# A change to a kernel

A Trainium2 kernel in raw Bass. Each change is traced through the code before it is run; then its result is given, and at the end why.

## The inputs

From the reference program:

~~~python
kernel_name = 'mk_xattn_ffn_d1_seqx_r8_2c07eb'
~~~

The reference program's inputs, by name, type and shape:

~~~text
x: float32 [16, 56, 256]
ctx_512: float32 [16, 1500, 64]
L0_xattn_Wq: float32 [256, 256]
L0_xattn_Wkv_expand: float32 [512, 64]
L0_xattn_Wout: float32 [256, 256]
L0_ffn_w_gate: float32 [1024, 256]
L0_ffn_w_up: float32 [1024, 256]
L0_ffn_w_down: float32 [256, 1024]
~~~

## The kernel

This version passes the check below. Parts that the changes do not touch are left out, as marked.

~~~python
from contextlib import ExitStack
from concourse import mybir
F32, BF16, F16 = mybir.dt.float32, mybir.dt.bfloat16, mybir.dt.float16
ALU = mybir.AluOpType
ACT = mybir.ActivationFunctionType
AX_X = mybir.AxisListType.X
P = 128
EPS = 1e-5
NEG = -3.0e38
MAGIC = 1.5 * 2.0 ** 23
CODED = MAGIC + 0x4600
NT_SLOT0 = 8
GU0 = NT_SLOT0
# ... lines 14 to 42 stand in the diff
           ('gpsimd', 'gpsimd'), ('vector', 'vector')]
FINISHER = ['gpsimd', 'gpsimd', 'gpsimd', 'gpsimd', 'gpsimd', 'vector', 'vector']
def xattn_ffn(nc, x, ctx_512, wq, wkv, wout, w_gate, w_up, w_down, out):
    B, S, C = x.shape
    L = ctx_512.shape[2]
    I = w_gate.shape[0]
    HD = 16
    R = 3
    NB = 4
    NH = C // HD
    T = B * S
    NT = T // P
    HALVES = C // P
    NP = B // 2
    PJ = NP // 2
    Q = 64
    RH = Q // HD
    HV = HD + 1
    CT = 2 * 2 * S
    KT = PJ * 2 * S
# ... lines 63 to 67 left out
    WN = I * C
    WF = WN // P
    PIECE = 1024
    NPIECE = WF // PIECE
    SCALE = float(HD) ** -0.5
    assert T % P == 0 and S <= Q and HALVES == 2 and NG == 2 and KT <= 512 and NT == 7 and L == Q and NP == GU0
# ... lines 74 to 82 stand in the diff
    for t in range(NT):
# ... lines 84 to 96 stand in the diff
    with ExitStack() as ctx:
        def sb(name, shape, dt=F32):
            return ctx.enter_context(nc.sbuf_tensor(name, shape, dt))
        def sem(name):
            return ctx.enter_context(nc.semaphore(name))
        x_sb = sb("x_sb", [P, NT, C])
        ctx_sb = sb("ctx_sb", [2 * S, PJ, 2, L])
        wq_sb = sb("wq_sb", [P, HALVES, C])
        wkv_in_sb = sb("wkv_in_sb", [P, 4, L])
        wkv_sb = sb("wkv_sb", [P, 4, 2, L])
        wo_sb = sb("wo_sb", [P, HALVES, C])
        wf_sb = sb("wf_sb", [P, 3, WF])
        xn_sb = sb("xn_sb", [P, 4, C])
        xnT = sb("xnT", [P, HALVES, T])
        wqT = sb("wqT", [P, HALVES, C])
        woT = sb("woT", [P, HALVES, C])
        wkvT = sb("wkvT", [P, 2 * C])
        ctxT = sb("ctxT", [P, KT + Q - S])
        kT = sb("kT", [P, 2, HALVES, KT])
        k_wide = sb("k_wide", [P, 2, HALVES, RH, KT])
        qT = sb("qT", [P, HALVES, B, Q])
# ... lines 118 to 130 left out
        minus_half = sb("minus_half", [P, 2])
        minus_magic = sb("minus_magic", [P, 1])
        table_in, table_out = sb("table_in", [P, 1]), sb("table_out", [P, 1])
        mean_w = sb("mean_w", [P, P])
        stats = sb("stats", [P, 2 * NT, 6])
        mv = sb("mv", [P, 2 * NT, 2])
        veps = sb("veps", [P, 2 * NT])
        negm = sb("negm", [P, 2 * NT])
        rstd = sb("rstd", [P, 2 * NT])
# ... lines 140 to 159 left out
        MI = [ctx.enter_context(nc.psum_tensor(f"bank{i}", [P, 512], F32)) for i in range(NB)]
        x_in = [sem(f"x_in{i}") for i in range(len(X_PARTS))]
        ctx_in = sem("ctx_in")
        ctx2_in = sem("ctx2_in")
        wkv_in, wq_in, wo_in, wkv_ready = sem("wkv_in"), sem("wq_in"), sem("wo_in"), sem("wkv_ready")
        wf_in = [sem(f"wf_in{i}") for i in range(3)]
        wt_in = [sem(f"wt_in{i}") for i in range(3)]
        out_done = sem("out_done")
        const_ready = sem("const_ready")
        pads_ready = sem("pads_ready")
        max_ready, stats_ready = sem("max_ready"), sem("stats_ready")
        y_amax_ready, y_scale_ready = sem("y_amax_ready"), sem("y_scale_ready")
        h_amax_ready, h_scale_ready = sem("h_amax_ready"), sem("h_scale_ready")
# ... lines 173 to 178 stand in the diff
        scores_written, sub_ready = sem("scores_written"), sem("sub_ready")
        exp_ready, rden_ready = sem("exp_ready"), sem("rden_ready")
        veps_ready, negm_ready, rstd_ready = sem("veps_ready"), sem("negm_ready"), sem("rstd_ready")
        y_ready = sem("y_ready")
        yint_ready = sem("yint_ready")
        asum_ready = sem("asum_ready")
        w_inv_ready = sem("w_inv_ready")
        w_int_ready, tern_ready = sem("w_int_ready"), sem("tern_ready")
        gu_written, silu_ready, h_ready = sem("gu_written"), sem("silu_ready"), sem("h_ready")
        gu_scale_ready = sem("gu_scale_ready")
        table_in_ready = sem("table_in_ready")
        warm_ready = sem("warm_ready")
        o_ready = sem("o_ready")
        r_ready = sem("r_ready")
        hint_ready = {(e, c): sem(f"hint_{e}{c}") for e in ("gpsimd", "vector") for c in range(NG)}
# ... lines 194 to 196 left out
        def wait_read(eng, *jobs):
            for bank in range(NB):
                counts = [misc_no[j] // NB + 1 for j in jobs if misc_no[j] % NB == bank]
                if counts:
                    eng.wait_ge(misc_read[bank], max(counts))
        def misc_read_at(job):
            return misc_read[misc_no[job] % NB], misc_no[job] // NB + 1
# ... lines 204 to 207 left out
        CONSTS = ["ident", "minus_half", "head_mask", "sel", "causal", "ident_h"]
        def const(eng, name):
            eng.wait_ge(const_ready, CONSTS.index(name) + 1)
        def x_part(t):
            return next(i for i, (a, b) in enumerate(X_PARTS) if a <= t < b)
        def widen(eng, ops, slot, engine):
            for c, hf, g in WIDENINGS.get((slot, engine), []):
                j0, j1 = KEY_GROUPS[c][g]
# ... lines 216 to 222 stand in the diff
        x_v = x.rearrange("b s c -> (b s) c").rearrange("(t p) c -> p t c", p=P)
        out_v = out.rearrange("b s c -> (b s) c").rearrange("(t p) c -> p t c", p=P)
        def round_h(eng, ops, engine, t, c):
            if ROUNDER[t][c] != engine:
                return
            eng.wait_ge(r_ready, t + 1)
            if t >= 2:
                eng.wait_ge(misc_written, misc_no[("ht", t - 2)] + 1)
            ops.tensor_scalar(h_int[:, t % 2, c, :], h_sb[:, t % 3, GC * c:GC * c + GC], r_tok[:, 1, t:t + 1], CODED,
# ... lines 232 to 238 stand in the diff
            elif kind == "ctx":
                c, par = divmod(i, 2)
# ... lines 241 to 246 stand in the diff
                eng.dma_start(wq_sb[:, :, :], wq.rearrange("(o p) c -> p o c", p=P)).then_inc(wq_in, 16)
            elif kind == "wo":
                eng.dma_start(wo_sb[:, :, :], wout.rearrange("(o p) c -> p o c", p=P)).then_inc(wo_in, 16)
            else:
                w = (w_gate, w_up, w_down)[i]
                eng.dma_start(wf_sb[:, i, :].rearrange("p (a c) -> p a c", c=w.shape[1]),
                              w.rearrange("(a p) c -> p a c", p=P)).then_inc(wf_in[i], 16)
        def read_misc(eng, copy, job):
            n = misc_no[job]
            kind, i = job[0], job[1]
            bank = MI[n % NB]
            eng.wait_ge(misc_written, n + 1)
            if kind == "wkvT":
                last = copy(wkvT[:, :], bank[:, :])
# ... lines 261 to 275 stand in the diff
                    last = copy(v_wide[:, VB * i:VB * i + VB, :, HV * par:HV * par + HD],
                                bank[:, :].rearrange("p (b h d) -> p b h d", b=VB, d=HD),
                                scale=parity_mask[:, par:par + 1])
            elif kind == "mean":
                last = copy(w_scale[:, i:i + 1], bank[:, 0:1], bias=EPS)
            elif kind == "tr":
                if i >= 2:
                    eng.wait_ge(misc_written, misc_no[("pv", i - 2)] + 1)
                n0 = 4 * 2 * S * job[2]
                last = copy(pT[:, i % 2, n0:n0 + 4 * 2 * S].rearrange("p (m b q) -> p m b q", m=4, b=2),
                            bank[:, :].rearrange("p (m b q) -> p m b q", m=4, b=2)[:, :, :, 0:S])
            elif kind == "aT":
                last = copy(attnT[:, :, 2 * S * i:2 * S * i + 2 * S].rearrange("p i (b q) -> p i b q", b=2),
                            bank[:, 0:C].rearrange("p (i b q) -> p i b q", i=HALVES, b=2)[:, :, :, 0:S])
            elif kind == "xqT":
                codes = bank[:, :].bitcast(F16)[:, 0:C].rearrange("p (i o) -> p i o", i=HALVES)
                last = copy(xqT[:, i, :, :], codes, scale=256.0, bias=-1536.0)
            elif kind == "ht":
                if i >= 2:
                    eng.wait_ge(misc_written, misc_no[("dn", i - 2)] + 1)
                last = copy(hT[:, i % 2, :, :], bank[:, :].bitcast(F16).rearrange("p (c q) -> p c q", c=NC8),
                            scale=256.0, bias=-1536.0)
            last.then_inc(misc_read[n % NB], 1)
        def read_misc_jobs(eng, copy, engine, s):
            for job in misc[s]:
                if reader(job) == engine:
                    read_misc(eng, copy, job)
# ... lines 303 to 316 left out
        def _(pool):
# ... lines 318 to 322 left out
            own = sem("pool_chain")
# ... lines 324 to 336 left out
            done(nc.gpsimd.tensor_tensor(head_mask[:, 0:RH], head_mask[:, 0:RH], head_mask[:, RH:2 * RH], ALU.add))
# ... lines 338 to 341 left out
            link(nc.gpsimd.affine_select(out=causal[0:Q, :], in_=causal[0:Q, :], compare_op=ALU.is_ge, fill=NEG,
                                         base=0, pattern=[[-1, S]], channel_multiplier=1))
            done(nc.gpsimd.affine_select(out=causal[Q:, :], in_=causal[Q:, :], compare_op=ALU.is_ge, fill=NEG,
                                         base=0, pattern=[[-1, S]], channel_multiplier=1))
# ... lines 346 to 382 stand in the diff
                if s in OP_AT:
                    moments_to_factors(NT + OP_AT[s])
            def second_rstd(s):
                if s in OP_AT:
                    power(NT + OP_AT[s])
            def second_layer_norm(s):
                if s in OP_AT:
                    t = OP_AT[s]
# ... lines 391 to 393 left out
                    normalise(NT + t, t, y_sb[:, t % 2, :], yn_ready)
            def round_tokens(s):
                if s in AMAX_AT:
                    t = AMAX_AT[s]
                    pool.wait_ge(y_ready, t + 1)
                    if t >= 2:
                        pool.wait_ge(misc_written, misc_no[("xqT", t - 2)] + 1)
                    nc.gpsimd.tensor_scalar(y_int[:, t % 2, :], y_sb[:, t % 2, :], r_tok[:, 0, t:t + 1], CODED,
                                            ALU.mult, ALU.add).then_inc(yint_ready, 1)
            def round_weights(s):
                for i in range(3 * NPIECE):
                    if s == ROUND_SLOTS[i]:
# ... lines 406 to 408 left out
                        nc.gpsimd.tensor_scalar(piece, piece, w_inv[:, w:w + 1], MAGIC, ALU.mult,
                                                ALU.add).then_inc(w_int_ready, 1)
# ... lines 411 to 414 left out
            def add_residual(s):
                t = s - DN0
                if 0 <= t < NT and FINISHER[t] != "vector":
                    wait_read(pool, ("dn", t))
                    nc.gpsimd.tensor_tensor(o_sb[:, t, :], o_sb[:, t, :], x_sb[:, t, :],
                                            ALU.add).then_inc(o_ready, 1)
# ... lines 421 to 437 left out
        def _(act):
            def load_tables(function):
                nc.scalar.activation(table_out[:, :], table_in[:, :], function)
            for name in ACT_LOADS:
                if name == "tables":
                    act.wait_ge(table_in_ready, 1)
                    load_tables(ACT.Exp)
                else:
# ... lines 446 to 452 stand in the diff
                    act.wait_ge(sub_ready, u + 1)
                    nc.scalar.activation(probs[:, u % R, :, 0:S], probs[:, u % R, :, 0:S],
                                         ACT.Exp).then_inc(exp_ready, 1)
# ... lines 456 to 466 stand in the diff
                    read_misc(act, copy, ("tr", u, 0))
                    read_misc(act, copy, ("tr", u, 1))
            def sum_magnitudes(s):
                if s in ABS_SLOTS:
                    w = ABS_SLOTS.index(s)
# ... lines 472 to 474 left out
            def ternary_signs(s):
                for i in range(3 * NPIECE):
                    if s == SIGN_SLOTS[i]:
# ... lines 478 to 482 left out
            def silu_gate(s, c):
                t = s - GU0
                if 0 <= t < NT:
# ... lines 486 to 490 left out
                    nc.scalar.activation(g_sb[:, t % 2, GC * c:GC * c + GC], SC[:, j % 4, :], ACT.Silu,
                                         scale=s_out[:, 0, t:t + 1]).then_inc(silu_ready, 1)
            def read_gated(s):
                if 0 <= s - HT0 < NT:
                    read_misc(act, copy, ("ht", s - HT0))
            def scale_down_product(s):
                t = s - DN0
                if 0 <= t < NT and FINISHER[t] != "vector":
                    n = misc_no[("dn", t)]
                    act.wait_ge(misc_written, n + 1)
                    act.wait_ge(dn_scale_ready, t + 1)
# ... lines 502 to 519 stand in the diff
        @block.vector
        def _(dve):
            def copy(dst, src, scale=None, bias=None):
                if bias is not None:
                    return nc.vector.tensor_scalar(dst, src, 1.0, bias, ALU.mult, ALU.add)
                if scale is not None:
                    return nc.vector.tensor_scalar(dst, src, scale, 1.0, ALU.mult, ALU.mult)
                return nc.vector.tensor_copy(dst, src)
            nc.vector.memset(table_in[:, :], 0.0).then_inc(table_in_ready, 1)
            nc.vector.memset(warm[:, :], 0.0).then_inc(warm_ready, 1)
            for par in range(2):
                for half in range(2):
                    rows = slice(Q * half, Q * half + Q)
# ... lines 533 to 535 left out
            nc.vector.memset(qT[:, :, :, S:], 0.0)
            nc.vector.memset(ctxT[:, KT:], 0.0)
            nc.vector.memset(pT[:, :, NH // 2 * 2 * S:], 1.0)
            nc.vector.memset(probs[:, :, :, S:], 0.0).then_inc(pads_ready, 1)
            def ln1_moments(first, last):
                for t in range(first, last):
                    dve.wait_ge(x_in[x_part(t)], 16)
                    nc.vector.bn_stats(stats[:, t, :], x_sb[:, t, :]).then_inc(stats_ready, 1)
                for t in range(first, last):
                    dve.wait_ge(stats_ready, t + 1)
                    nc.vector.bn_aggr(mv[:, t, :], stats[:, t, :]).then_inc(mv_ready, 1)
# ... lines 547 to 563 stand in the diff
                u = s
                if u < NP:
                    dve.wait_ge(scores_written, u + 1)
                    nc.vector.tensor_reduce(mx[:, u % R, :].rearrange("p (r h) -> p r h", r=2), scores_of(u), axis=AX_X,
                                            op=ALU.max).then_inc(max_ready, 1)
            def subtract_maxima(s):
                u = s
                if u < NP:
                    dve.wait_ge(max_ready, u + 1)
                    if u >= R:
                        dve.wait_ge(misc_written, misc_no[("tr", u - R, 1)] + 1)
                    nc.vector.tensor_tensor(probs[:, u % R, :, 0:S].rearrange("p (r h) k -> p r h k", r=2),
                                            scores_of(u),
# ... lines 577 to 584 stand in the diff
                    dve.wait_ge(misc_written, n + 1)
                    nc.vector.reciprocal(rden[:, u % 2, :, None], sums[:, :, HD:HV]).then_inc(rden_ready, 1)
                    dve.wait_ge(rden_ready, u + 1)
                    if u >= 2:
                        dve.wait_ge(misc_written, misc_no[("aT", u - 2)] + 1)
                    nc.vector.tensor_tensor(attn[:, u % 2, :].rearrange("p (h d) -> p h d", h=NH), sums[:, :, 0:HD],
# ... lines 591 to 599 stand in the diff
                if s in OP_AT:
                    t = OP_AT[s]
                    n = misc_no[("op", t)]
                    dve.wait_ge(misc_written, n + 1)
                    nc.vector.tensor_tensor(x_sb[:, t, :], MI[n % NB][:, 0:C], x_sb[:, t, :],
                                            ALU.add).then_inc(misc_read[n % NB], 1)
            def second_stats(s):
                if s in OP_AT:
                    t = OP_AT[s]
                    wait_read(dve, ("op", t))
                    nc.vector.bn_stats(stats[:, NT + t, :], x_sb[:, t, :]).then_inc(stats_ready, 1)
            def second_moments(s):
                if s in OP_AT:
                    t = OP_AT[s]
                    dve.wait_ge(stats_ready, NT + t + 1)
                    nc.vector.bn_aggr(mv[:, NT + t, :], stats[:, NT + t, :]).then_inc(mv_ready, 1)
# ... lines 616 to 621 left out
            def token_scales(s):
                if s in AMAX_AT:
                    t = AMAX_AT[s]
                    dve.wait_ge(y_amax_ready, t + 1)
                    nc.vector.tensor_scalar(s_tok[:, 0, t:t + 1], amax[:, 0, t:t + 1], 1.0 / 127.0, EPS,
                                            ALU.mult, ALU.add).then_inc(y_scale_ready, 1)
# ... lines 628 to 632 left out
            def gate_up_scales(s):
                if s in AMAX_AT:
# ... lines 635 to 637 left out
                    nc.vector.tensor_tensor(s_out[:, 0:2, t], w_scale[:, 0:2], s_tok[:, 0, t:t + 1].to_broadcast([P, 2]),
                                            ALU.mult).then_inc(gu_scale_ready, 1)
# ... lines 640 to 644 left out
            def gate_times_up(s, c):
                t = s - GU0
                if 0 <= t < NT:
# ... lines 648 to 653 left out
                    nc.vector.scalar_tensor_tensor(h_sb[:, t % 3, cols], SC[:, j % 4, :], s_out[:, 1, t:t + 1],
                                                   g_sb[:, t % 2, cols], ALU.mult, ALU.mult).then_inc(h_ready, 1)
# ... lines 656 to 661 left out
            def gated_scales(s):
                t = s - GU0
                if 0 <= t < NT:
                    dve.wait_ge(h_amax_ready, t + 1)
                    nc.vector.tensor_scalar(s_tok[:, 1, t:t + 1], amax[:, 1, t:t + 1], 1.0 / 127.0, EPS,
                                            ALU.mult, ALU.add).then_inc(h_scale_ready, 1)
            def invert_gated_scales(s):
                t = s - GU0
                if 0 <= t < NT:
# ... lines 671 to 673 left out
                    nc.vector.tensor_tensor(s_out[:, 2, t:t + 1], s_tok[:, 1, t:t + 1], w_scale[:, 2:3],
                                            ALU.mult).then_inc(dn_scale_ready, 1)
# ... lines 676 to 679 left out
            def add_down_product(s):
                t = s - DN0
                if 0 <= t < NT:
                    if FINISHER[t] != "vector":
                        return
                    n = misc_no[("dn", t)]
                    dve.wait_ge(misc_written, n + 1)
                    dve.wait_ge(dn_scale_ready, t + 1)
# ... lines 688 to 694 stand in the diff
                read_misc_banks(s)
                first_moments(s)
                token_scales(s)
                invert_token_scales(s)
                add_attention(s)
                second_stats(s)
                gate_up_scales(s)
                second_moments(s)
# ... lines 703 to 709 stand in the diff
                second_stats(s)
                gate_up_scales(s)
# ... lines 712 to 717 stand in the diff
                gated_scales(s)
                invert_gated_scales(s)
                round_gated(s, 0)
# ... lines 721 to 723 left out
        def _(pe):
            def mm(*a, **k):
                return nc.tensor.matmul(*a, **k)
            def take_bank(job):
                n = misc_no[job]
# ... lines 729 to 731 left out
            def write_values(i):
                jobs = [("v", i), ("v", i + 2)]
                assert misc_no[jobs[1]] == misc_no[jobs[0]] + 1
                wait_read(pe, ("wkvT", 0), ("ctxT", 0))
                pe.wait_ge(pads_ready, 1)
                both = [take_bank(job) for job in jobs]
                wv = wkvT[:, C:2 * C].rearrange("l (h e d) -> l e h d", e=2, d=HD)
                for b in range(VB):
                    c0 = S * (VB * i + b)
                    for half in range(2):
                        rows = slice(Q * half, Q * half + Q)
                        for par in range(2):
                            last = mm(both[half][Q * par:Q * par + Q, P * b:P * b + P], ctxT[rows, c0:c0 + Q],
                                      wv[rows, par, :, :], start=True, stop=True)
                            if b == VB - 1 and par == 1:
                                last.then_inc(misc_written, 1)
            def write_misc(job):
                kind, i = job[0], job[1]
# ... lines 750 to 753 left out
                bank = take_bank(job)
                if kind == "wkvT":
                    const(pe, "ident")
                    pe.wait_ge(wkv_ready, 1)
                    for o in range(4):
                        last = nc.tensor.transpose(bank[:, P * o:P * o + P],
                                                   wkv_sb[:, o, :, :].rearrange("p e l -> p (e l)"), ident[:, :])
                elif kind == "ctxT":
                    pe.wait_ge(ctx_in, 32)
                    pe.wait_ge(ctx2_in, 32)
                    for j in range(PJ):
# ... lines 765 to 774 stand in the diff
                    for a in range(HALVES):
                        for o in range(HALVES):
# ... lines 777 to 793 stand in the diff
                    last = mm(bank[:, 0:1], mean_w[:, :], asum[:, i:i + 1], start=True, stop=True)
                elif kind == "xqT":
                    pe.wait_ge(yint_ready, i + 1)
                    const(pe, "ident_h")
                    codes = y_int[:, i % 2, :].bitcast(F16)
                    for a in range(HALVES):
                        last = nc.tensor.transpose(bank[:, :].bitcast(F16)[:, P * a:P * a + P],
                                                   codes[:, 2 * P * a:2 * P * a + 2 * P:2], ident_h[:, :])
                last.then_inc(misc_written, 1)
            def scores(s):
                u = s
                if u >= NP:
                    return
                c, j = divmod(u, PJ)
                b = 2 * (u % 2)
                if u >= 2:
                    pe.wait_ge(sub_ready, u - 1)
# ... lines 811 to 818 stand in the diff
                for r in range(2):
                    rows = slice(Q * r, Q * r + Q)
                    for par in range(2):
                        out_ = SC[Q * par:Q * par + Q, b + r, 0:2 * CT].rearrange("p (h k) -> p h k", k=S)
                        mm(out_, sel[rows, :], causal[rows, None, :].to_broadcast([Q, 2 * RH, S]), start=True, stop=False)
                for hf in range(HALVES):
                    for r in range(2):
                        rows = slice(Q * r, Q * r + Q)
                        for par in range(2):
                            c0 = S * (2 * j + par)
                            out_ = SC[Q * par:Q * par + Q, b + r, CT * hf:CT * hf + CT]
                            last = mm(out_.rearrange("p (h k) -> p h k", k=S), qT[rows, hf, 2 * u + par, :],
                                      k_wide[rows, c, hf, :, c0:c0 + S], start=False, stop=(hf == HALVES - 1))
                last.then_inc(scores_written, 1)
            def transpose_probabilities(s):
                u = s - 1
                if 0 <= u < NP:
                    pe.wait_ge(exp_ready, u + 1)
                    for r in range(2):
                        bank = take_bank(("tr", u, r))
# ... lines 839 to 843 left out
                        last.then_inc(misc_written, 1)
            def products_with_v(s):
                u = s - 1
                if 0 <= u < NP:
                    bank = take_bank(("pv", u))
                    wait_read(pe, ("tr", u, 0), ("tr", u, 1), ("v", u // 2))
                    for m in range(NH // 2):
                        r, hf, e = m // 4, m % 4 // 2, m % 2
                        jp = 4 * hf + 2 * r + e
                        for par in range(2):
                            c0 = 2 * S * m + S * par
# ... lines 855 to 862 stand in the diff
                    for a in range(HALVES):
                        last = nc.tensor.transpose(bank[:, P * a:P * a + P], attn[:, u % 2, P * a:P * a + P], ident[:, :])
                    last.then_inc(misc_written, 1)
            def gate_up(s, c):
                t = s - GU0
                if 0 <= t < NT:
                    for w in range(2):
                        j = 4 * t + 2 * c + w
                        if j == 0:
                            pe.wait_ge(sub_ready, NP)
# ... lines 873 to 893 left out
            def output_projection(s):
                if s in OP_AT:
                    t = OP_AT[s]
                    need = (P * (t + 1) - 1) // (2 * S)
                    bank = take_bank(("op", t))
                    wait_read(pe, ("woT", 0), *[("aT", u) for u in range(need + 1)])
# ... lines 900 to 902 left out
                    last.then_inc(misc_written, 1)
            def transpose_gated(s):
                t = s - HT0
                if 0 <= t < NT:
# ... lines 907 to 914 left out
                    last.then_inc(misc_written, 1)
            def down_projection(s):
                t = s - DN0
                if 0 <= t < NT:
                    bank = take_bank(("dn", t))
# ... lines 920 to 922 left out
                    for c in range(NC8):
                        last = mm(bank[:, 0:C], hT[:, t % 2, c, :], wdT[:, :, c, :],
                                  start=(c == 0), stop=(c == NC8 - 1))
# ... lines 926 to 943 stand in the diff
_INS = ["x", "ctx_512", "L0_xattn_Wq", "L0_xattn_Wkv_expand", "L0_xattn_Wout",
        "L0_ffn_w_gate", "L0_ffn_w_up", "L0_ffn_w_down"]
_OUTS = [((16, 56, 256), "float32")]
# ... lines 947 to 963 left out
~~~

## The check

Each version is built for the chip and then run in the instruction-level simulator with its race detector on. The run must end, and the outputs must be finite and agree with the reference within bounds. A version can fail by a data race, a semaphore race, a deadlock, NaN or inf, wrong values, a read of memory that it has not written, or a refusal by the build. The simulator fills memory that was never written with NaN and refuses most reads of bytes that still belong to an earlier tile.

## Change 1, to the kernel above

~~~diff
--- before.py
+++ after.py
@@ -14,29 +14,33 @@
 HT0 = GU0 + 2
 DN0 = HT0 + 1
 OP_SLOTS = [3, 4, 5, 6, 7, 8, 9]
-AMAX_SLOTS = [4, 5, 6, 7, 8, 9, 10]
-XQ_SLOTS = [5, 6, 7, 8, 9, 10, 11]
-LN1_SLOTS = [0, 0, 1]
-ABS_SLOTS = [0, 1, 2]
-MEAN_SLOTS = [1, 2, 3]
-ROUND_SLOTS = [2, 2, 3, 4, 4, 5]
-SIGN_SLOTS = [3, 3, 4, 5, 5, 6]
+AMAX_SLOTS = [4, 5, 6, 7, 8, 10, 11]
+XQ_SLOTS = [5, 6, 7, 8, 10, 12, 13]
+LN1_SLOTS = {-1: [2], 0: [3], 1: [4], 2: [5], 3: [6]}
+ABS_SLOTS = [1, 2, 3]
+MEAN_SLOTS = [2, 3, 4]
+ROUND_SLOTS = [3, 3, 4, 4, 5, 5]
+SIGN_SLOTS = [4, 4, 5, 5, 6, 6]
 WARM_PRODUCTS = 9
 WARM_MORE = {('wkvT', 0): 3, ('ctxT', 0): 2}
 X_PARTS = [(0, 2), (2, 4), (4, 7)]
 SYNC_LOADS = ['x0', 'ctx0', 'ctx1', 'x1', 'x2', 'f0', 'wo0', 'f1', 'f2']
-ACT_LOADS = ['wkv0', 'wq0', 'ctx2', 'ctx3', 'tables']
-MISC_JOBS = {-1: [('wkvT', 0), ('ctxT', 0), ('wqT', 0), ('k', 0, 0), ('k', 0, 1), ('xT', 0), ('xT', 1), ('q', 0)],
-             0: [('v', 0), ('v', 2), ('xT', 2), ('xT', 3), ('q', 1)],
-             1: [('k', 1, 0), ('k', 1, 1), ('xT', 4), ('xT', 5), ('woT', 0)],
-             2: [('v', 1), ('v', 3), ('q', 2)],
-             3: [('xT', 6)],
-             4: [('q', 3)]}
-VECTOR_READS = [('ctxT', 0), ('xT', 1), ('k', 0, 1), ('woT', 0)]
+ACT_LOADS = ['wkv0', 'wq0', 'ctx2', 'ctx3', 'tables', 'twice']
+K_FIRST, K_REST, K_ALL = (0, 1), (1, 4), (0, 4)
+MISC_JOBS = {-1: [('wkvT', 0), ('ctxT', 0), ('wqT', 0), ('k', 0, K_FIRST, (0, 1)), ('xT', 0), ('q', 0, 1)],
+             0: [('k', 0, K_REST, (0,)), ('k', 0, K_REST, (1,)), ('xT', 1), ('v', 0), ('v', 2), ('q', 1, 2)],
+             1: [('xT', 2), ('xT', 3), ('q', 2, 4)],
+             2: [('k', 1, K_ALL, (0,)), ('k', 1, K_ALL, (1,)), ('v', 1), ('v', 3)],
+             3: [('woT', 0), ('xT', 4), ('xT', 5), ('q', 4, 6)],
+             4: [('xT', 6)],
+             5: [('q', 6, 8)]}
+VECTOR_READS = [('ctxT', 0), ('xT', 1), ('k', 0, K_REST, (1,)), ('woT', 0)]
+EXP_BEHIND = {0: 6}
 KEY_GROUPS = [[(0, 1), (1, 2), (2, 4)], [(0, 2), (2, 4)]]
-WIDENINGS = {(-1, 'vector'): [(0, 0, 0), (0, 1, 0)],
-             (-1, 'gpsimd'): [(0, 0, 1), (0, 1, 1)],
-             (0, 'gpsimd'): [(0, 0, 2), (0, 1, 2)],
+WIDENINGS = {(-1, 'vector'): [(0, 0, 0)],
+             (-1, 'gpsimd'): [(0, 1, 0)],
+             (0, 'gpsimd'): [(0, 0, 1), (0, 1, 1)],
+             (1, 'gpsimd'): [(0, 0, 2), (0, 1, 2)],
              (2, 'gpsimd'): [(1, 0, 0), (1, 1, 0)],
              (3, 'gpsimd'): [(1, 0, 1), (1, 1, 1)]}
 ROUNDER = [('gpsimd', 'gpsimd'), ('gpsimd', 'gpsimd'), ('gpsimd', 'gpsimd'), ('gpsimd', 'gpsimd'), ('gpsimd', 'gpsimd'),
@@ -74,9 +78,13 @@
     SLOTS = DN0 + NT
     OP_AT = {s: t for t, s in enumerate(OP_SLOTS)}
     AMAX_AT = {s: t for t, s in enumerate(AMAX_SLOTS)}
-    for slots in (OP_SLOTS, AMAX_SLOTS, LN1_SLOTS, ABS_SLOTS, MEAN_SLOTS, ROUND_SLOTS, SIGN_SLOTS):
+    for slots in (OP_SLOTS, AMAX_SLOTS, ABS_SLOTS, MEAN_SLOTS, ROUND_SLOTS, SIGN_SLOTS):
         assert slots == sorted(slots)
-    assert len(OP_AT) == len(AMAX_AT) == NT and LN1_SLOTS[-1] < OP_SLOTS[0]
+    assert len(OP_AT) == len(AMAX_AT) == NT
+    DV = 2
+    assert [t for s in sorted(LN1_SLOTS) for t in LN1_SLOTS[s]] == list(range(DV, NT)) and max(LN1_SLOTS) <= OP_SLOTS[0]
+    K_JOBS = [job for s in sorted(MISC_JOBS) for job in MISC_JOBS[s] if job[0] == "k"]
+    Q_JOBS = [job for s in sorted(MISC_JOBS) for job in MISC_JOBS[s] if job[0] == "q"]
     misc = {s: list(MISC_JOBS.get(s, [])) for s in range(-1, SLOTS)}
     for w in range(3):
         misc[MEAN_SLOTS[w]] += [("mean", w)]
@@ -84,13 +92,14 @@
         misc[XQ_SLOTS[t]] += [("xqT", t)]
     misc_no = {job: n for n, job in enumerate(misc[-1])}
     for s in range(SLOTS):
-        at_jobs = [("aT", s - 2)] if 0 <= s - 2 < NP else []
+        at_jobs = [("aT", s - 2)] if 0 <= s - 2 < NP - 1 else []
         tr_jobs = [("tr", s - 1, 0), ("tr", s - 1, 1)] if 0 <= s - 1 < NP else []
         op_jobs = [("op", OP_AT[s])] if s in OP_AT else []
         pv_jobs = [("pv", s - 1)] if 0 <= s - 1 < NP else []
         ht_jobs = [("ht", s - HT0)] if 0 <= s - HT0 < NT else []
         dn_jobs = [("dn", s - DN0)] if 0 <= s - DN0 < NT else []
-        for job in at_jobs + tr_jobs + misc[s] + op_jobs + pv_jobs + ht_jobs + dn_jobs:
+        at_last = [("aT", NP - 1)] if s == NP else []
+        for job in at_jobs + tr_jobs + misc[s] + op_jobs + pv_jobs + at_last + ht_jobs + dn_jobs:
             misc_no[job] = len(misc_no)
     def reader(job):
         return "vector" if job in VECTOR_READS else "scalar"
@@ -173,6 +182,7 @@
         dn_scale_ready = sem("dn_scale_ready")
         mv_ready = sem("mv_ready")
         xn_ready, yn_ready = sem("xn_ready"), sem("yn_ready")
+        veps_first, rstd_first, xn_first = sem("veps_first"), sem("rstd_first"), sem("xn_first")
         kw_ready = [[sem(f"kw_ready{c}{g}") for g in range(len(KEY_GROUPS[c]))] for c in range(2)]
         misc_written = sem("misc_written")
         misc_read = [sem(f"misc_read{i}") for i in range(NB)]
@@ -216,7 +226,7 @@
                 cols = slice(2 * S * j0, 2 * S * j1)
                 n = 2 * S * (j1 - j0)
                 const(eng, "head_mask")
-                wait_read(eng, ("k", c, hf))
+                wait_read(eng, *[job for job in K_JOBS if job[1] == c and job[2][0] <= j0 < job[2][1] and hf in job[3]])
                 ops.tensor_tensor(k_wide[:, c, hf, :, cols], kT[:, c, hf, None, cols].to_broadcast([P, RH, n]),
                                   head_mask[:, 0:RH, None].to_broadcast([P, RH, n]),
                                   ALU.mult).then_inc(kw_ready[c][g], 1)
@@ -232,7 +242,7 @@
                               ALU.mult, ALU.add).then_inc(hint_ready[engine, c], 1)
         block = ctx.enter_context(nc.Block())
         def load(eng, name):
-            kind, i = name[:-1], int(name[-1])
+            kind, i = (name[:-1], int(name[-1])) if name[-1].isdigit() else (name, 0)
             if kind == "x":
                 a, b = X_PARTS[i]
                 eng.dma_start(x_sb[:, a:b, :], x_v[:, a:b, :]).then_inc(x_in[i], 16)
@@ -241,6 +251,10 @@
                 b0 = 2 * PJ * c + par
                 eng.dma_start(ctx_sb[S * par:S * par + S, :, c, :],
                               ctx_512[b0:2 * PJ * (c + 1):2, 0:S, :].rearrange("b k l -> k b l")).then_inc((ctx_in, ctx2_in)[c], 16)
+            elif kind == "twice":
+                eng.wait_ge(wkv_in, 16)
+                nc.scalar.activation(wkv_sb[:, :, :, :], wkv_in_sb[:, :, None, :].to_broadcast([P, 4, 2, L]),
+                                     ACT.Copy).then_inc(wkv_ready, 1)
             elif kind == "wkv":
                 eng.dma_start(wkv_in_sb[:, :, :], wkv.rearrange("(o p) c -> p o c", p=P)).then_inc(wkv_in, 16)
             elif kind == "wq":
@@ -261,15 +275,19 @@
             elif kind == "ctxT":
                 last = copy(ctxT[:, 0:KT], bank[:, 0:KT])
             elif kind == "k":
-                last = copy(kT[:, i, job[2], :], bank[:, 0:KT])
+                (j0, j1), hfs = job[2:]
+                n = 2 * S * (j1 - j0)
+                last = copy(kT[:, i, hfs[0]:hfs[-1] + 1, 2 * S * j0:2 * S * j1],
+                            bank[:, 0:len(hfs) * n].rearrange("p (i k) -> p i k", i=len(hfs)))
             elif kind in ("wqT", "woT"):
                 last = copy((wqT if kind == "wqT" else woT)[:, :, :],
                             bank[:, :].rearrange("p (i o) -> p i o", i=HALVES))
             elif kind == "xT":
                 last = copy(xnT[:, :, P * i:P * i + P], bank[:, 0:C].rearrange("p (i o) -> p i o", i=HALVES))
             elif kind == "q":
-                last = copy(qT[:, :, 4 * i:4 * i + 4, 0:S],
-                            bank[:, 0:2 * CT].rearrange("p (i b q) -> p i b q", i=HALVES, q=S), scale=SCALE)
+                p0, p1 = job[1:]
+                last = copy(qT[:, :, 2 * p0:2 * p1, 0:S],
+                            bank[:, 0:2 * CT * (p1 - p0) // 2].rearrange("p (i b q) -> p i b q", i=HALVES, q=S), scale=SCALE)
             elif kind == "v":
                 eng.wait_ge(pads_ready, 1)
                 for par in range(2):
@@ -346,37 +364,34 @@
             const(pool, "causal")
             link(nc.gpsimd.memset(ident_h[:, :], 0.0))
             done(diagonal(ident_h[:, :], 0, P))
-            def moments_to_factors(i, n=1):
-                pool.wait_ge(mv_ready, i + n)
-                nc.gpsimd.tensor_scalar(veps[:, i:i + n], mv[:, i:i + n, 1], 1.0, EPS,
-                                        ALU.mult, ALU.add).then_inc(veps_ready, n)
-                nc.gpsimd.tensor_scalar(negm[:, i:i + n], mv[:, i:i + n, 0], -1.0, 1.0,
-                                        ALU.mult, ALU.mult).then_inc(negm_ready, n)
-            def power(i, n=1):
-                pool.wait_ge(veps_ready, i + n)
-                nc.gpsimd.tensor_tensor(rstd[:, i:i + n], veps[:, i:i + n], minus_half[:, 0:n],
-                                        ALU.pow).then_inc(rstd_ready, n)
+            def moments_to_factors(i):
+                pool.wait_ge(mv_ready, i + 1)
+                nc.gpsimd.tensor_scalar(veps[:, i:i + 1], mv[:, i:i + 1, 1], 1.0, EPS,
+                                        ALU.mult, ALU.add).then_inc(veps_ready, 1)
+                nc.gpsimd.tensor_scalar(negm[:, i:i + 1], mv[:, i:i + 1, 0], -1.0, 1.0,
+                                        ALU.mult, ALU.mult).then_inc(negm_ready, 1)
+            def power(i):
+                pool.wait_ge(veps_ready, i + 1 - DV)
+                nc.gpsimd.tensor_tensor(rstd[:, i:i + 1], veps[:, i:i + 1], minus_half[:, 0:1],
+                                        ALU.pow).then_inc(rstd_ready, 1)
             def normalise(i, t, dst, ready):
-                pool.wait_ge(negm_ready, i + 1)
-                pool.wait_ge(rstd_ready, i + 1)
+                pool.wait_ge(negm_ready, i + 1 - DV)
+                pool.wait_ge(rstd_ready, i + 1 - DV)
                 nc.gpsimd.tensor_scalar(dst, x_sb[:, t, :], negm[:, i:i + 1], rstd[:, i:i + 1],
                                         ALU.add, ALU.mult).then_inc(ready, 1)
-            def ln1(t):
-                if t >= 4:
-                    pool.wait_ge(misc_written, misc_no[("xT", t - 4)] + 1)
-                normalise(t, t, xn_sb[:, t % 4, :], xn_ready)
-            for t in range(0, 4, 2):
-                moments_to_factors(t, 2)
-                power(t, 2)
-                ln1(t)
-                ln1(t + 1)
+            def first_layer_norm(s):
+                for t in LN1_SLOTS.get(s, []):
+                    moments_to_factors(t)
+                    power(t)
+                    if t >= 4:
+                        pool.wait_ge(misc_written, misc_no[("xT", t - 4)] + 1)
+                    normalise(t, t, xn_sb[:, t % 4, :], xn_ready)
+            for t in range(DV):
+                pool.wait_ge(veps_first, t + 1)
+                nc.gpsimd.tensor_tensor(rstd[:, t:t + 1], veps[:, t:t + 1], minus_half[:, 0:1],
+                                        ALU.pow).then_inc(rstd_first, 1)
+            first_layer_norm(-1)
             widen(pool, nc.gpsimd, -1, "gpsimd")
-            def first_layer_norm(s):
-                for i, at in enumerate(LN1_SLOTS):
-                    if s == at:
-                        moments_to_factors(4 + i)
-                        power(4 + i)
-                        ln1(4 + i)
             def widen_k(s):
                 widen(pool, nc.gpsimd, s, "gpsimd")
             def second_variance(s):
@@ -446,7 +461,9 @@
                     load(act, name)
             def copy(dst, src, scale=1.0, bias=0.0):
                 return nc.scalar.activation(dst, src, ACT.Copy, scale=scale, bias=bias)
-            read_misc_jobs(act, copy, "scalar", -1)
+            for job in misc[-1]:
+                if reader(job) == "scalar":
+                    read_misc(act, copy, job)
             def exponentials(s):
                 u = s
                 if 0 <= u < NP:
@@ -456,11 +473,13 @@
             def load_silu_tables(s):
                 if s == NP - 1:
                     load_tables(ACT.Silu)
-            def read_misc_banks(s):
-                read_misc_jobs(act, copy, "scalar", s)
-            def read_attention(s):
-                if 0 <= s - 2 < NP:
-                    read_misc(act, copy, ("aT", s - 2))
+            def read_misc_banks(s, first, last):
+                jobs = [job for job in misc[s] if reader(job) == "scalar"]
+                for job in jobs[first:last]:
+                    read_misc(act, copy, job)
+            def read_attention(u):
+                if 0 <= u < NP:
+                    read_misc(act, copy, ("aT", u))
             def read_probabilities(s):
                 u = s - 1
                 if 0 <= u < NP:
@@ -502,18 +521,22 @@
                     nc.scalar.activation(o_sb[:, t, :], MI[n % NB][:, 0:C], ACT.Copy,
                                          scale=s_out[:, 2, t:t + 1]).then_inc(misc_read[n % NB], 1)
             for s in range(NT_SLOT0):
-                read_attention(s)
+                read_attention(s - 2)
                 read_probabilities(s)
+                read_misc_banks(s, 0, EXP_BEHIND.get(s, 0))
                 exponentials(s)
-                read_misc_banks(s)
+                read_misc_banks(s, EXP_BEHIND.get(s, 0), None)
                 ternary_signs(s)
                 sum_magnitudes(s)
                 load_silu_tables(s)
             for s in range(NT_SLOT0, SLOTS):
-                read_attention(s)
+                if s == NT_SLOT0:
+                    read_attention(s - 2)
                 read_probabilities(s)
-                read_misc_banks(s)
+                read_misc_banks(s, 0, None)
                 silu_gate(s, 0)
+                if s == NT_SLOT0:
+                    read_attention(s - 1)
                 silu_gate(s, 1)
                 read_gated(s)
                 scale_down_product(s)
@@ -547,17 +570,22 @@
             def scores_of(u):
                 b = 2 * (u % 2)
                 return SC[:, b:b + 2, 0:2 * CT].rearrange("p r (h k) -> p r h k", k=S)
-            ln1_moments(0, 2)
-            dve.wait_ge(wkv_in, 16)
-            nc.vector.tensor_copy(wkv_sb[:, :, :, :],
-                                  wkv_in_sb[:, :, None, :].to_broadcast([P, 4, 2, L])).then_inc(wkv_ready, 1)
-            read_misc(dve, copy, ("ctxT", 0))
-            ln1_moments(2, 4)
-            nc.vector.memset(mean_w[:, :], 1.0 / WN).then_inc(pads_ready, 1)
+            for t in range(DV):
+                ln1_moments(t, t + 1)
+                dve.wait_ge(mv_ready, t + 1)
+                nc.vector.tensor_scalar(veps[:, t:t + 1], mv[:, t, 1:2], 1.0, EPS,
+                                        ALU.mult, ALU.add).then_inc(veps_first, 1)
+            for t in range(DV):
+                dve.wait_ge(rstd_first, t + 1)
+                nc.vector.tensor_scalar(xn_sb[:, t, :], x_sb[:, t, :], mv[:, t, 0:1], rstd[:, t:t + 1],
+                                        ALU.subtract, ALU.mult).then_inc(xn_first, 1)
             for job in misc[-1]:
-                if reader(job) == "vector" and job != ("ctxT", 0):
+                if reader(job) == "vector":
                     read_misc(dve, copy, job)
             widen(dve, nc.vector, -1, "vector")
+            nc.vector.memset(mean_w[:, :], 1.0 / WN).then_inc(pads_ready, 1)
+            for t in LN1_SLOTS[-1]:
+                ln1_moments(t, t + 1)
             def read_misc_banks(s):
                 read_misc_jobs(dve, copy, "vector", s)
             def score_maxima(s):
@@ -577,8 +605,7 @@
                                             mx[:, u % R, :].rearrange("p (r h) -> p r h", r=2)[:, :, :, None]
                                             .to_broadcast([P, 2, NH // 2, S]),
                                             ALU.subtract).then_inc(sub_ready, 1)
-            def divide_by_sums(s):
-                u = s - 2
+            def divide_by_sums(u):
                 if 0 <= u < NP:
                     n = misc_no[("pv", u)]
                     sums = MI[n % NB][:, 0:NH * HV].rearrange("p (h d) -> p h d", h=NH)
@@ -591,9 +618,8 @@
                                             rden[:, u % 2, :, None].to_broadcast([P, NH, HD]),
                                             ALU.mult).then_inc(misc_read[n % NB], 1)
             def first_moments(s):
-                for i, at in enumerate(LN1_SLOTS):
-                    if s == at:
-                        ln1_moments(4 + i, 5 + i)
+                for t in LN1_SLOTS.get(s, []):
+                    ln1_moments(t, t + 1)
             def widen_k(s):
                 widen(dve, nc.vector, s, "vector")
             def add_attention(s):
@@ -688,7 +714,7 @@
                     nc.vector.scalar_tensor_tensor(o_sb[:, t, :], MI[n % NB][:, 0:C], s_out[:, 2, t:t + 1],
                                                    x_sb[:, t, :], ALU.mult, ALU.add).then_inc(misc_read[n % NB], 1)
             for s in range(NT_SLOT0):
-                divide_by_sums(s)
+                divide_by_sums(s - 2)
                 score_maxima(s)
                 token_maxima(s)
                 subtract_maxima(s)
@@ -703,7 +729,8 @@
                 invert_weight_scale(s)
                 widen_k(s)
             for s in range(NT_SLOT0, SLOTS):
-                divide_by_sums(s)
+                if s == NT_SLOT0:
+                    divide_by_sums(s - 2)
                 token_maxima(s)
                 add_attention(s)
                 token_scales(s)
@@ -712,6 +739,8 @@
                 invert_token_scales(s)
                 second_moments(s)
                 read_misc_banks(s)
+                if s == NT_SLOT0:
+                    divide_by_sums(s - 1)
                 gate_times_up(s, 0)
                 gate_times_up(s, 1)
                 gated_maxima(s)
@@ -765,10 +794,13 @@
                         last = nc.tensor.transpose(bank[:, 2 * S * j:2 * S * j + 2 * S], ctx_sb[:, j, :, :].rearrange("p c l -> p (c l)"),
                                                    ident[0:2 * S, 0:2 * S])
                 elif kind == "k":
-                    hf = job[2]
                     rows = slice(Q * i, Q * i + Q)
+                    (j0, j1), hfs = job[2:]
+                    n = 2 * S * (j1 - j0)
                     wait_read(pe, ("wkvT", 0), ("ctxT", 0))
-                    last = mm(bank[:, 0:KT], wkvT[rows, P * hf:P * hf + P], ctxT[rows, 0:KT], start=True, stop=True)
+                    for k, hf in enumerate(hfs):
+                        last = mm(bank[:, n * k:n * k + n], wkvT[rows, P * hf:P * hf + P],
+                                  ctxT[rows, 2 * S * j0:2 * S * j1], start=True, stop=True)
                 elif kind in ("wqT", "woT"):
                     pe.wait_ge(wq_in if kind == "wqT" else wo_in, 16)
                     w = wq_sb if kind == "wqT" else wo_sb
@@ -777,17 +809,22 @@
                             last = nc.tensor.transpose(bank[:, C * a + P * o:C * a + P * o + P],
                                                        w[:, o, P * a:P * a + P], ident[:, :])
                 elif kind == "xT":
-                    pe.wait_ge(xn_ready, i + 1)
+                    if i < DV:
+                        pe.wait_ge(xn_first, i + 1)
+                    else:
+                        pe.wait_ge(xn_ready, i + 1 - DV)
                     for a in range(HALVES):
                         last = nc.tensor.transpose(bank[:, P * a:P * a + P], xn_sb[:, i % 4, P * a:P * a + P],
                                                    ident[:, :])
                 elif kind == "q":
-                    t = (CT * (i + 1) - 1) // P
+                    p0, p1 = job[1:]
+                    n = 2 * S * (p1 - p0)
+                    t = (2 * S * p1 - 1) // P
                     wait_read(pe, ("wqT", 0), *[("xT", n) for n in range(t + 1)])
                     for o in range(HALVES):
                         for a in range(HALVES):
-                            last = mm(bank[:, CT * o:CT * o + CT], wqT[:, a, P * o:P * o + P],
-                                      xnT[:, a, CT * i:CT * i + CT], start=(a == 0), stop=(a == HALVES - 1))
+                            last = mm(bank[:, n * o:n * o + n], wqT[:, a, P * o:P * o + P],
+                                      xnT[:, a, 2 * S * p0:2 * S * p1], start=(a == 0), stop=(a == HALVES - 1))
                 elif kind == "mean":
                     pe.wait_ge(pads_ready, 2)
                     pe.wait_ge(asum_ready, i + 1)
@@ -811,8 +848,7 @@
                 if u == 0:
                     const(pe, "causal")
                     pe.wait_ge(pads_ready, 1)
-                if u % 2 == 0:
-                    wait_read(pe, ("q", u // 2))
+                wait_read(pe, *[job for job in Q_JOBS if job[1] == u])
                 for g, (j0, _) in enumerate(KEY_GROUPS[c]):
                     if j0 == j:
                         pe.wait_ge(kw_ready[c][g], HALVES)
@@ -855,8 +891,7 @@
                             last = mm(bank[Q * par:Q * par + Q, 2 * HV * jp:2 * HV * jp + 2 * HV], pT[:, u % 2, c0:c0 + Q],
                                       v_wide[:, 2 * u + par, jp, :], start=True, stop=True)
                     last.then_inc(misc_written, 1)
-            def transpose_attention(s):
-                u = s - 2
+            def transpose_attention(u):
                 if 0 <= u < NP:
                     bank = take_bank(("aT", u))
                     wait_read(pe, ("pv", u))
@@ -926,18 +961,21 @@
                     last.then_inc(misc_written, 1)
             for s in range(NT_SLOT0):
                 scores(s)
-                transpose_attention(s)
+                transpose_attention(s - 2)
                 transpose_probabilities(s)
                 misc_products(s)
                 output_projection(s)
                 products_with_v(s)
             for s in range(NT_SLOT0, SLOTS):
-                transpose_attention(s)
+                if s == NT_SLOT0:
+                    transpose_attention(s - 2)
                 transpose_probabilities(s)
                 misc_products(s)
                 output_projection(s)
                 products_with_v(s)
                 gate_up(s, 0)
+                if s == NT_SLOT0:
+                    transpose_attention(s - 1)
                 gate_up(s, 1)
                 transpose_gated(s)
                 down_projection(s)
~~~

### Trace

1. Diff, hunk by hunk.
   - Constants: new AMAX, XQ, LN1, ABS, MEAN, ROUND and SIGN slots, a `twice` load, k and q jobs keyed by pair ranges, and `EXP_BEHIND`.
   - Numbering: `DV`, `K_JOBS` and `Q_JOBS` are added, and aT 7 moves to slot 8 after pv 7.
   - Semaphores `veps_first`, `rstd_first` and `xn_first` are added.
   - `widen` waits on `K_JOBS`; `load` gains `twice`.
   - `read_misc` has new k and q branches (kT, qT, misc banks).
   - Pool: first-norm functions, with counts shifted by DV. ACT: sliced bank reads, aT 7 read late.
   - Vector: it normalises tokens 0 and 1, and `mean_w` moves.
   - PE: k, xT and q products, the score wait, and the place of aT 7.

2. Sizes. B=16, S=56, C=256, NP=8, PJ=4, KT=448, CT=224, NB=4, NT=7. The misc numbers start at slot -1: wkvT 0, ctxT 1, wqT 2, k first 3, xT0 4, q(0,1) 5. Slot 0: k rest 6 and 7, xT1 8, v 9 and 10, q(1,2) 11. Slot 1: tr 12 and 13, xT2 14, xT3 15, q(2,4) 16, pv0 17. The assertion that v jobs are adjacent holds (9, 10), and again for v1 and v3 (23, 24).

3. Does numbering match PE issue in slot 8? The list is aT6 63, tr 64 and 65, xqT3 66, op5 67, pv7 68, aT7 69. PE runs `transpose_attention(s - 2)`, probabilities, misc, projection, `products_with_v`, `gate_up(s, 0)`, then `transpose_attention(s - 1)`. `gate_up` uses SC, so the misc order agrees. In slot 9, op6 needs aT up to 895//112=7, already issued.

4. `twice`: `name[-1]` is a letter, so kind is "twice". It waits for `wkv_in` 16, and ACT writes the same [P,4,2,L] region and increments `wkv_ready` once. PE waits `wkv_ready` 1. SBUF to SBUF on ScalarE is legal.

5. Norm counts. Token 2 gives `veps_ready` 1, and `power(2)` waits 2+1-2=1. Token 6 gives 5, and second norm 0 (i=7) waits 6. That needs `first_layer_norm(3)` before `second_rstd(3)` on pool; the pool loop is left out. For tokens 0 and 1, vector waits `mv_ready` t+1, writes veps, pool waits `veps_first`, and vector waits `rstd_first`. `minus_half` precedes "causal" in `CONSTS`, which pool has awaited. PE waits `xn_first` for i<2 and `xn_ready` i-1 afterwards. These close.

6. Reuse of xn_sb: token 4 takes slot 0 after xT0 is written, and PE had waited `xn_first` 1 there, so vector's write precedes pool's.

7. Shapes of q: p1-p0=1 gives n=112, two halves 224 columns, and `2 * CT * 1 // 2`=224, so b=2. For a range of two, 448 columns and b=4. Reads of xnT need xT up to 0, 1, 3, 5, 6, all numbered earlier. The comprehension's `n` does not leak into PE's `n`.

8. Shapes of k: first 2·112=224 columns into kT[:, 0, 0:2, 0:112], rest 336 each, all 448 each. PSUM columns fit a 512-column bank. The `start=True` products of one bank are single matmuls on disjoint columns, so clearing bits loses no sum.

9. Is the variable `n` safe in `read_misc`? The function begins `n = misc_no[job]` and `bank = MI[n % NB]`. The k branch now runs `n = 2 * S * (j1 - j0)`. The function ends `last.then_inc(misc_read[n % NB], 1)`. For k first, n becomes 112, and 112%4=0; 336%4 and 448%4 are also 0. Job 3 lives in bank 3, yet its increment goes to `misc_read[0]`. No printed line restores `n`.

10. Consequence for bank 3. `widen(dve, nc.vector, -1, "vector")` waits job 3: `misc_read[3]` ≥ 3//4+1 = 1. The other bank 3 jobs are 7 (a k job, also incrementing 0) and 11 in slot 0. PE reaches slot 0 through `scores(0)`, which waits `kw_ready[0][0]` ≥ 2. Those two increments come from the vector and pool widenings, both blocked on `misc_read[3]`. Nothing can release them, so a deadlock is certain if the run gets that far.

11. Consequence for bank 0, which is met sooner. ACT reads in order wkvT, wqT, k first, xT0, q. `misc_read[0]` goes to 1 after wkvT and 2 after k first. The q(0,1) job on PE runs `wait_read(pe, ("wqT", 0), *[("xT", n) ...])`. For xT0 that is `misc_read[0]` ≥ 4//4+1 = 2, so the k increment meets it before ACT copies xT0 into xnT.

12. Can PE actually get there before the copy? PE issues the two xT0 transposes, then takes bank 1, where ctxT was already read for the k product. `misc_read[2]` ≥ 1 came from wqT before k. ACT handles k before xT0, and its xT0 copy cannot start until the last transpose completes (`misc_written` 5). If k's copy has finished while PE is at the transposes, the q matmul follows at once and reads xnT[:, 0, 0:112], which nothing has written. If k's copy is late, its increment still does not cover ACT's xT0 copy behind it on that queue, so PE may be released before that copy writes. The read and the ACT write are also unordered, hence a data race too.

13. Remaining places. `EXP_BEHIND` reads four jobs of slot 0 before exp 0; PE writes them after `scores(0)`, so it adds no cycle by itself. AMAX 10 and 11 precede XQ 12 and 13. The vector `mean_w` memset still gives the second `pads_ready`. The k widenings cover j 0..1, 1..2, 2..4, and `K_JOBS` selects the right jobs.

14. Weighing. The overwritten `n` is certain on every schedule. The first event should be the q(0,1) matmul taking unwritten xnT; the race with ACT's copy follows, and the standstill on `misc_read[3]` comes last. The forecast is failure by a read of memory never written, with deadlock as the nearest alternative if the simulator lets that read through.

Verdict before the run: it reads memory that it has not written, or goes out of bounds (chance of passing: 2 in 100).

### Result

The version failed with a data race.

~~~text
RaceCondition: Single-core race (core 0)
READ(xnT) without proper synchronization with prior op WRITE(xnT) which is Activation instruction #10, but this READ is only synchronized with Activation instructions through #9.
Prior Instruction I-351 : ACT Activation wait:S[misc_written]>=5 out=[dt.float32@xnT_set:[[1792, 128], [896, 2], [1, 128]]] in=[dt.float32@bank0_set:[[512, 128], [1, 256]], 0, 1, 0] func=ActivationFunctionType.Copy  update:S[misc_read0]++1
Current Instruction I-1016 :  PE Matmult wait:S[misc_read2]>=1 out=[dt.float32@bank1_set:[[512, 128], [1, 112]]] in=[dt.float32@xnT_set:[[1792, 128], [1, 112]], dt.float32@wqT_set:[[512, 128], [1, 128]]] start_tensor_calc=True stop_tensor_calc=False tile_size=(128, 128) tile_position=(0, 0) 
~~~

## Trying a fix

Steps 9, 11 and 12 found it: the overwritten `n` sends job 3's increment to `misc_read[0]`, so matmul I-1016 is ordered only through Activation #9, not xT0's copy I-351 (#10). The width needs its own name; the bank's `n` must survive.

~~~diff
--- before.py
+++ after.py
@@ -277,7 +277,7 @@
             elif kind == "k":
                 (j0, j1), hfs = job[2:]
-                n = 2 * S * (j1 - j0)
+                width = 2 * S * (j1 - j0)
                 last = copy(kT[:, i, hfs[0]:hfs[-1] + 1, 2 * S * j0:2 * S * j1],
-                            bank[:, 0:len(hfs) * n].rearrange("p (i k) -> p i k", i=len(hfs)))
+                            bank[:, 0:len(hfs) * width].rearrange("p (i k) -> p i k", i=len(hfs)))
             elif kind in ("wqT", "woT"):
                 last = copy((wqT if kind == "wqT" else woT)[:, :, :],
~~~

With `n` left as the job number, k jobs 3, 6 and 7 credit banks 3, 2 and 3, so the q wait for count 2 on `misc_read[0]` is met only by xT0's copy, and the widenings get `misc_read[3]`. The patch adds no count or space. The remaining risk is a hidden second fault, above all the pool's left-out slot order, where `first_layer_norm(3)` must precede `second_rstd(3)`. A pass is likely. Chance of passing: 77 in 100.

The patched version passed the check.

The run confirms that keeping `n` as the job number closes the race and leaves no fault that the check finds; the patched version was not run on a chip. It cures the fault, adds no wait and gives up no part of the change. The worry over `first_layer_norm(3)` and `second_rstd(3)` rested on left-out lines, and the pass shows no fault there. The standstill of step 10 was never run.

## Why change 1 failed

The rule comes from the code: job j's release must go to `misc_read[j % NB]`, because `wait_read` counts per bank. Before the change the k branch used `job[2]` and never assigned `n`.

A chip would be harmed too: engines synchronise only through semaphores, so PE may read stale xnT. If it proceeds, both first widenings wait for a release of bank 3 that never comes (not run).

The trace in hindsight. Steps 9 to 11 reached the cause. The error is in step 14. Step 12 rightly says of the unordered pair "hence a data race too", but step 14 ranks "the q(0,1) matmul taking unwritten xnT" first, with the race after it. That took one possible timing as the first report, while the missing order holds on every schedule.

Step 11 already had the proof: the threshold of 2 is met by k's increment, so no wait in the printed q branch covers ACT's xT0 copy. Step 14's own test, "certain on every schedule", is met by the missing order and not by an unwritten read; the standstill is certain too, but it lies behind the race. Step 14 also names deadlock as "the nearest alternative", which passes over the race that step 12 had found.

To carry over. When a change assigns a name inside one branch of a function, check whether that name already holds a value that is used later, here as the semaphore index in `misc_read[n % NB]`. If a wrong increment lets a reader pass without covering the writer, weigh the missing order before any particular timing of stale or unwritten bytes.
